# A change to a kernel

A Trainium2 kernel in raw Bass. Each change is traced through the code before it is run; then its result is given, and at the end why.

## The inputs

From the reference program:

~~~python
kernel_name = 'mk_gnn_ffn_d1_gnn_r8_61d928'
~~~

The reference program's inputs, by name, type and shape:

~~~text
x: float32 [6250, 256]
src: int32 [200000]
dst: int32 [200000]
L0_gnn_W1: float32 [256, 512]
L0_gnn_b1: float32 [512]
L0_gnn_W2: float32 [512, 256]
L0_gnn_b2: float32 [256]
L0_ffn_gate_w: float32 [256, 16]
L0_ffn_gate_b: float32 [16]
L0_ffn_w1: float32 [16, 256, 512]
L0_ffn_b1: float32 [16, 512]
L0_ffn_w2: float32 [16, 512, 256]
L0_ffn_b2: float32 [16, 256]
L0_ffn_gamma: float32 [256]
L0_ffn_beta: float32 [256]
~~~

## The kernel

This version passes the check below. Parts that the changes do not touch are left out, as marked.

~~~python
import concourse.bass as bass
from concourse import mybir
from contextlib import ExitStack
def prog(nc, x, src, dst, W1, b1, W2, b2, gate_w, gate_b, ew1, eb1, ew2, eb2, gamma, beta, out, list_d, off_d, slots_d, eo_d, xb_d, yn_d):
    fp32, fp16, i32 = mybir.dt.float32, mybir.dt.float16, mybir.dt.int32
    ALU, ACT, AX = mybir.AluOpType, mybir.ActivationFunctionType, mybir.AxisListType
    DS = bass.ds
    N, F = x.shape
    E = src.shape[0]
    HID = W1.shape[1]
    NP, NT = 125, 50
    BT = 4
    BN = BT * NP
    NS = -(-NT // BT)
    NB = NS * NT
    EC = E // NP
    C = 2048
    LEVELS = 7
    BASE = 128
    SENTINEL = (NB + 50 + BASE) << 16
    K = 3
    WIN = 128 * K
    LAST_START = 128 * C - WIN
    HH, HL = 21, 32
    HP = 400
    PIECES = EC // HP
    UP = 2.0 ** 11
    GU = 10
    OR = 5
    AR = 2
    HJ = 4
    EPS = 1e-5
    X, EH = ew1.shape[0], ew1.shape[2]
    KT = 2 * NT
    NCH = (KT * NP + X * 127) // 128
    HA = EH // 128
    GR = 5
    FH = F // 128
    LR = 4
    kept, kept2 = [], []
    ctx = ExitStack()
    with ctx:
        def sb(name, shape, dt):
            return ctx.enter_context(nc.sbuf_tensor(name, shape, dt))
        def sem(name):
            return ctx.enter_context(nc.semaphore(name))
        XN, XS = FH * NS * BN, NT * F
        arena = sb("arena", [128, XN + 2 * XS], fp32)
        xnT = arena[:, 0:XN].rearrange("p (a n) -> p a n", a=FH)
        x_sb = arena[0:NP, XN:XN + XS].rearrange("p (t f) -> p t f", t=NT)
        halves = arena[:, XN + XS:].bitcast(fp16).rearrange("p (a n) -> p a n", a=2)
        xh = halves[0:NP, 0, :].rearrange("p (t f) -> p t f", t=NT)
        xl = halves[0:NP, 1, :].rearrange("p (t f) -> p t f", t=NT)
        scratch = halves[0:NP, :, :].rearrange("p a n -> p (a n)").bitcast(i32)
        edges = [scratch[:, i * EC:(i + 1) * EC] for i in range(8)]
        srcs, dsts, ta, tb, tc, td, te, tf = edges
        hots = [m[0:NP, :, :].rearrange("p a n -> p (a n)").bitcast(fp16)[:, 0:(HH + HL) * HP]
                for m in (xnT, halves)]
        hot_hi = [h[:, 0:HH * HP].rearrange("p (g v j) -> p g v j", v=HH, j=HJ) for h in hots]
        hot_lo = [h[:, HH * HP:].rearrange("p (v j) -> p v j", j=HP) for h in hots]
        keys = [sb(f"keys{i}", [128, C], fp32) for i in range(2)]
        listed = sb("listed", [128, C, 2], fp32)
# ... lines 63 to 66 left out
        rown = sb("rown", [128, 1], i32)
        bit = sb("bit", [128, 1], i32)
        sign = sb("sign", [128, LEVELS + 1], fp32)
        toggle = sb("toggle", [128, LEVELS + 1], fp32)
        before = sb("before", [128, 128], fp32)
# ... lines 72 to 90 left out
        hst = rows[:, :, 0:FH * NP].rearrange("p u (a n) -> p u a n", a=FH)
        ohs = (listed[:, :, :].rearrange("p c w -> p (c w)").bitcast(fp16)[:, 0:OR * K * BN]
               .rearrange("p (o k n) -> p o k n", o=OR, k=K))
        small = sb("small", [128, OR * K * 64], fp32)
        ohd = small[:, :].bitcast(fp16).rearrange("p (o k n) -> p o k n", o=OR, k=K)
        zeros = small[:, 0:F]
        sqs = [small[:, 0:HID], rows[:, :, :].rearrange("p u n -> p (u n)")]
        atn = sb("atn", [NP, AR, BN], fp16)
        win = sb("win", [128, GU, K, 2], fp32)
        rel = sb("rel", [128, 2, K], fp32)
        firsts = sb("firsts", [128, NB], fp32)
        places = sb("places", [128, BN], fp16)
        wf = sb("wf", [128, FH, F], fp32)
        w1s = keys[0][:, 0:FH * HID].rearrange("p (a n) -> p a n", a=FH)
# ... lines 105 to 115 left out
        rnd = sb("rnd", [1, 8], i32)
        offrow = sb("offrow", [1, HH * HL], i32)
        yn = halves[0:NP, :, :].rearrange("p a n -> p (a n)").bitcast(fp32).rearrange("p (t f) -> p t f", t=NT)
        area = xnT[:, :, :].rearrange("p a n -> p (a n)")
        at = [0]
        def carve(n, rows=128):
            at[0] += n
            return area[0:rows, at[0] - n:at[0]]
# ... lines 124 to 133 left out
        WN = FH * EH + HA * F
# ... lines 135 to 166 left out
        erow = take(NCH, dt=i32)[0:1, :]
# ... lines 168 to 174 left out
        ps = ctx.enter_context(nc.psum_tensor("ps", [128, 8, 512], fp32))
# ... lines 176 to 182 left out
        s_const = sem("s_const")
# ... lines 184 to 186 left out
        s_cnt, s_base, s_mx, s_mxT, s_rounds = sem("s_cnt"), sem("s_base"), sem("s_mx"), sem("s_mxT"), sem("s_rounds")
# ... lines 188 to 190 left out
        s_listed, s_list, s_out = sem("s_listed"), sem("s_list"), sem("s_out")
        s_x, s_diag, s_folded = sem("s_x"), sem("s_diag"), sem("s_folded")
        s_var, s_std, s_ln = sem("s_var"), sem("s_std"), sem("s_ln")
        s_xs, s_hi, s_lo, s_lnT, s_lnE = sem("s_xs"), sem("s_hi"), sem("s_lo"), sem("s_lnT"), sem("s_lnE")
        s_win = [sem(f"s_win{u}") for u in range(GU)]
        s_winfree, s_rel, s_oh, s_built, s_at, s_main, s_agg = (
            sem(n) for n in ("s_winfree", "s_rel", "s_oh", "s_built", "s_at", "s_main", "s_agg"))
        s_started = sem("s_started")
        s_round, s_offnew, s_tabs = sem("s_round"), sem("s_offnew"), sem("s_tabs")
        s_w, s_w1T, s_w1Te, s_wf, s_wfe = sem("s_w"), sem("s_w1T"), sem("s_w1Te"), sem("s_wf"), sem("s_wfe")
# ... lines 201 to 217 left out
        s_used, s_y, s_v3, s_std3, s_sh3, s_norm, s_fin, s_xb = (
            sem(n) for n in ("s_used", "s_y", "s_v3", "s_std3", "s_sh3", "s_norm", "s_fin", "s_xb"))
        block = ctx.enter_context(nc.Block())
        @block.gpsimd
        def _(pool):
            nc.gpsimd.memset(ident[:, :], 0.0).then_inc(s_const, 1)
            nc.gpsimd.memset(zeros[:, :], 0.0).then_inc(s_z, 1)
            nc.gpsimd.memset(before[:, :], 1.0).then_inc(s_const, 1)
            pool.wait_ge(s_const, 2)
            nc.gpsimd.affine_select(out=ident[:, :], in_=ident[:, :], compare_op=ALU.not_equal, fill=1.0,
# ... lines 228 to 235 left out
            nc.gpsimd.affine_select(out=cube[:, :, :], in_=cube[:, :, :], compare_op=ALU.not_equal, fill=1.0,
                                    base=0, pattern=[[-HJ, HH], [-1, HJ]], channel_multiplier=1).then_inc(s_const, 1)
            nc.gpsimd.iota(places[:, :], pattern=[[1, BN]], base=0, channel_multiplier=0,
                           allow_small_or_imprecise_dtypes=True).then_inc(s_const, 1)
            nc.gpsimd.iota(firsts[:, :], pattern=[[512, NB]], base=512 * BASE, channel_multiplier=0,
                           allow_small_or_imprecise_dtypes=True).then_inc(s_const, 1)
            def low_half(t, u):
                pool.wait_ge(s_hi, t + 1)
                nc.gpsimd.tensor_tensor(xl[:, DS(t, 1), :].rearrange("p a f -> p (a f)"), xs[:, u, :],
                                        xh[:, DS(t, 1), :].rearrange("p a f -> p (a f)"), ALU.subtract).then_inc(s_lo, 1)
            with pool.Fori(0, NT - 1, 2) as t:
                for u in range(2):
                    low_half(t + u, u)
            nc.gpsimd.iota(eix[:, :], pattern=[[1, X]], base=0, channel_multiplier=0,
                           allow_small_or_imprecise_dtypes=True).then_inc(s_con2, 1)
            nc.gpsimd.iota(eix64[:, :], pattern=[[1, X]], base=64, channel_multiplier=0,
                           allow_small_or_imprecise_dtypes=True).then_inc(s_con2, 1)
            nc.gpsimd.tensor_copy(before16[:, :], before[0:NP, 0:NP]).then_inc(s_con2, 1)
            nc.gpsimd.memset(ones16[:, :], 1.0).then_inc(s_con2, 1)
            pool.wait_ge(s_gam, 32)
# ... lines 256 to 268 left out
            def store(j, u):
                pool.wait_ge(s_eo, j + 1 + LR)
                pool.dma_start(eo_d[DS(j * 128, 128), :], eo[:, u, :]).then_inc(s_store[u], 16)
# ... lines 272 to 286 left out
        def _(sp):
# ... lines 288 to 300 left out
            def weigh(w, e, lo):
                for a in range(2):
                    sp.wait_ge(s_sq, 2 * (lo + e) + a + 1)
                    sp.dma_start(sqs[a], w[DS(e, 1), a * w.shape[1] // 2:(a + 1) * w.shape[1] // 2, :].rearrange(
                        "e (p c) n -> p (e c n)", p=128)).then_inc(s_sqld[a], 16)
# ... lines 306 to 321 left out
                sp.dma_start(b1c[:, :], b1.rearrange("(a p) -> p a", p=128)).then_inc(s_w, 16)
            sp.dma_start(b2r[:, :], b2.rearrange("(a n) -> a n", a=1)).then_inc(s_w, 16)
            sp.wait_ge(s_rounds, 1)
            rounds = sp.value_load(rnd[0:1, 4:5], min_val=1, max_val=521)
            with sp.Fori(0, rounds) as r:
                sp.wait_ge(s_offnew, r + 1)
                sp.sem_inc(s_started, 1)
                with sp.Fori(0, NS * NT // GU) as g:
                    _, starts = nc.values_load_multi_w_load_instructions(
                        offrow[0:1, DS(g * GU, GU)], engines=[mybir.EngineType.SP], min_val=0, max_val=LAST_START)
                    for u in range(GU):
                        sp.wait_ge(s_winfree, (r * (NS * NT // GU) + g) * GU + u + 1)
                        sp.dma_start(win[:, u, :, :].rearrange("p k w -> p (k w)"),
                                     list_d[DS(starts[u], WIN), :].rearrange("(p k) w -> p (k w)", p=128)
                                     ).then_inc(s_win[u], 16)
                sp.drain().then_inc(s_round, 1)
            sp.wait_ge(s_hst, NT)
# ... lines 339 to 348 left out
            def stage_weights(e, u):
                sp.wait_ge(s_wlo, e + 1)
                sp.dma_start(staged[u][:, 0:FH * EH].rearrange("p (a n) -> p a n", a=FH),
                             ew1[DS(e, 1), :, :].rearrange("e (a p) n -> p (e a) n", p=128)).then_inc(s_stg[u], 16)
                sp.dma_start(staged[u][:, FH * EH:].rearrange("p (a n) -> p a n", a=HA),
                             ew2[DS(e, 1), :, :].rearrange("e (a p) n -> p (e a) n", p=128)).then_inc(s_stg[u], 16)
# ... lines 355 to 358 left out
            with sp.Fori(X // 2, X - 1, 2) as e:
                for u in range(2):
                    stage_weights(e + u, u)
            def load(j, u):
                e = sp.value_load(erow[0:1, DS(j, 1)], min_val=0, max_val=X - 1)
                sp.wait_ge(s_eo, j + 1)
                sp.sem_inc(s_started, 1)
                sp.dma_start(xr[:, u, :], slots_d[DS(j * 128, 128), :]).then_inc(s_xld[u], 16)
                sp.dma_start(wb2[:, u, :], eb2[DS(e, 1), :].to_broadcast([128, F])).then_inc(s_xld[u], 16)
            with sp.Fori(0, NCH - LR, LR) as j:
                for u in range(LR):
                    load(j + u, u)
            load(NCH - 1, 0)
            sp.wait_ge(s_ffn, NCH + 2)
            with sp.Fori(0, NT // GR) as g:
                sp.dma_start(yn[:, DS(g * GR, GR), :], yn_d.rearrange("(p t) f -> p t f", t=NT)[:, DS(g * GR, GR), :]
# ... lines 375 to 383 left out
        def _(dve):
            V = nc.vector
            chain = [0]
            def link(ins):
                chain[0] += 1
                ins.then_inc(s_chain, 1)
                dve.wait_ge(s_chain, chain[0])
            def after(ins):
                chain[0] += 1
                ins.then_inc(s_chain, 1)
            def join():
                dve.wait_ge(s_chain, chain[0])
            V.memset(keys[0][:, :].bitcast(i32), SENTINEL).then_inc(s_chain, 1)
            chain[0] += 1
            dve.wait_ge(s_const, 11)
            for lv in range(LEVELS + 1):
                link(V.tensor_scalar(bit[:, :], rown[:, :], lv, 1, ALU.logical_shift_right, ALU.bitwise_and))
                link(V.tensor_scalar(sign[:, lv:lv + 1], bit[:, :], -2.0, 1.0, ALU.mult, ALU.add))
            link(V.tensor_tensor(toggle[:, 1:], sign[:, 0:LEVELS], sign[:, 1:], ALU.mult))
            def split(whole, quotient, rest, t1):
                link(V.tensor_scalar(t1, whole, 1, None, ALU.logical_shift_right))
                link(V.tensor_scalar(quotient, t1, 1311, None, ALU.mult))
                link(V.tensor_scalar(quotient, quotient, 15, None, ALU.logical_shift_right))
                link(V.scalar_tensor_tensor(rest, quotient, -NT, whole, ALU.mult, ALU.add))
            dve.wait_ge(s_dst, 16)
            split(dsts, ta, tb, tf)
            dve.wait_ge(s_src, 16)
            split(srcs, tc, td, tf)
            link(V.tensor_scalar(te, td, 3, None, ALU.bitwise_and))
            link(V.scalar_tensor_tensor(tc, te, NP, tc, ALU.mult, ALU.add))
            link(V.tensor_scalar(td, td, 2, None, ALU.logical_shift_right))
            link(V.scalar_tensor_tensor(td, td, NT, tb, ALU.mult, ALU.add))
            link(V.scalar_tensor_tensor(tc, tc, 128, ta, ALU.mult, ALU.add))
            after(V.tensor_scalar(ta, td, 5, None, ALU.logical_shift_right))
# ... lines 418 to 424 left out
            def digits_hot(q):
                if q >= 2:
                    dve.wait_ge(s_hist, q - 1)
                for v in range(HH):
                    V.tensor_scalar(hot_hi[q % 2][:, :, v, :], hi16[:, q * HP:(q + 1) * HP].rearrange("p (g j) -> p g j", j=HJ),
                                    float(v), None, ALU.is_equal)
                for v in range(HL):
                    last = V.tensor_scalar(hot_lo[q % 2][:, v, :], lo16[:, q * HP:(q + 1) * HP], float(v), None, ALU.is_equal)
                last.then_inc(s_hot, 1)
# ... lines 434 to 445 left out
            def factors(s_stat, s_root, scale):
                dve.wait_ge(s_root, 1)
                link(V.reciprocal(rstd[:, :], var[:, :]))
                link(V.tensor_tensor(shift[:, :], mean[:, :], rstd[:, :], ALU.mult))
                V.tensor_scalar(rstd[:, :], rstd[:, :], scale, None, ALU.mult).then_inc(s_stat, 1)
            def offsets():
# ... lines 452 to 465 left out
                V.tensor_scalar(offi[:, :], offf[:, :], psO, None, ALU.add).then_inc(s_offi, 1)
                link(V.tensor_reduce(rnd[:, 0:1], psM, AX.X, ALU.max))
                link(V.tensor_scalar(rnd[:, 1:2], rnd[:, 0:1], WIN - 1, None, ALU.add))
                link(V.tensor_scalar(rnd[:, 2:3], rnd[:, 1:2], 7, None, ALU.logical_shift_right))
                link(V.tensor_scalar(rnd[:, 3:4], rnd[:, 2:3], 683, None, ALU.mult))
                V.tensor_scalar(rnd[:, 4:5], rnd[:, 3:4], 11, None, ALU.logical_shift_right).then_inc(s_rounds, 1)
            digits_hot(0)
            digits_hot(1)
            state = [0]
# ... lines 475 to 492 left out
            def now():
                return keys[state[0]][:, :]
# ... lines 495 to 542 left out
            dve.wait_ge(s_offrow, 16)
            V.tensor_scalar(offrow[:, :], offrow[:, :], LAST_START, None, ALU.min).then_inc(s_offnew, 1)
            dve.wait_ge(s_rounds, 1)
            rounds = dve.value_load(rnd[0:1, 4:5], min_val=1, max_val=521)
            dve.sem_inc(s_winfree, GU)
            dve.wait_ge(s_list, 16)
            dve.wait_ge(s_sq, 4 * X + 3)
            with dve.Fori(0, rounds) as r:
                with dve.Fori(0, NS) as S:
                    with dve.Fori(0, NT // GU) as G:
                        b0 = (S * (NT // GU) + G) * GU
                        n0 = r * NB + b0
                        for u in range(GU):
                            dve.wait_ge(s_win[u], (r * (NB // GU) + S * (NT // GU) + G) * 16 + 16)
                            V.tensor_tensor(rel[:, u % 2, :], win[:, u, :, 0],
                                            firsts[:, DS(b0 + u, 1)].to_broadcast([128, K]), ALU.subtract).then_inc(s_rel, 1)
                            dve.wait_ge(s_built, n0 + u + 1)
                            for k in range(K):
                                V.tensor_scalar(ohd[:, u % OR, k, :], places[:, 0:128], win[:, u, k, 1:2], None, ALU.is_equal)
                            dve.wait_ge(s_rel, n0 + u + 1)
                            for k in range(K):
                                last = V.tensor_scalar(ohs[:, u % OR, k, :], places[:, :], rel[:, u % 2, k:k + 1], None, ALU.is_equal)
                            last.then_inc(s_oh, 1)
                            V.tensor_copy(bit[0:1, :], rown[0:1, :]).then_inc(s_winfree, 1)
                    dve.wait_ge(s_main, r * NB + S * NT + NT + AR)
                    V.scalar_tensor_tensor(xnT[:, :, DS(S * BN, BN)], ps[:, 2:4, 0:BN], 1.0 / UP,
                                           xnT[:, :, DS(S * BN, BN)], ALU.mult, ALU.add).then_inc(s_agg, 1)
                dve.wait_ge(s_round, r + 1)
                V.tensor_scalar(offrow[:, :], offrow[:, :], WIN, LAST_START, ALU.add, ALU.min).then_inc(s_offnew, 1)
            dve.wait_ge(s_w1T, 1)
            for a in range(HID // 128):
# ... lines 574 to 586 left out
            def evacuate(t, u, first=False):
                dve.wait_ge(s_ynT, t + 1)
                if not first:
                    dve.wait_ge(s_lg, t - 1)
                V.tensor_copy(ynT[:, u, :, :], ps[:, u, 0:FH * NP].rearrange("p (a n) -> p a n", a=FH)).then_inc(s_ynE, 1)
# ... lines 592 to 599 left out
            def over_tiles(a, n):
                return a.rearrange("p (t e) -> p t e", t=1).to_broadcast([NP, n, X])
            def over_experts(a):
                return a.rearrange("p (t e) -> p t e", e=1).to_broadcast([NP, NT, X])
# ... lines 604 to 711 left out
            def rows(t):
                return yn[:, DS(t, 1), :].rearrange("p a f -> p (a f)")
# ... lines 714 to 753 left out
        def _(act):
            A = nc.scalar
            act.sem_inc(s_sq, 2)
            act.wait_ge(s_var, 1)
            act.wait_ge(s_const, 11)
            A.activation(var[:, :], var[:, :], ACT.Sqrt, bias=eps[0:NP, :], scale=1.0 / F).then_inc(s_std, 1)
            act.wait_ge(s_ln, NT + 1)
            act.wait_ge(s_hist, PIECES)
            def normalise(t, u, first=False):
                if not first:
                    act.wait_ge(s_lnT, t - 1)
# ... lines 765 to 797 left out
            act.wait_ge(s_sqld[0], 16 * (2 * X + 1))
            A.activation(sqs[0][:, 0:X * HA], sqs[0][:, 0:X * HA], ACT.Square, accum_out=squares[:, 4 * X:]).then_inc(s_sq, 1)
            act.wait_ge(s_rounds, 1)
            rounds = act.value_load(rnd[0:1, 4:5], min_val=1, max_val=521)
            act.sem_inc(s_at, AR)
            with act.Fori(0, rounds) as r:
                with act.Fori(0, NB // GU) as g:
                    n0 = (r * (NB // GU) + g) * GU
                    for u in range(GU):
                        act.wait_ge(s_built, n0 + u + 1 + OR)
                        act.wait_ge(s_main, n0 + u + 1)
                        A.activation(atn[:, u % AR, :], ps[0:NP, u % AR, 0:BN], ACT.Copy).then_inc(s_at, 1)
            act.wait_ge(s_agg, rounds * NS + 1)
            def stage(t, u, first=False):
                if not first:
                    act.wait_ge(s_lin, t - 1)
                A.activation(hst[:, u, :, :], xnT[:, :, DS(t * NP, NP)], ACT.Copy).then_inc(s_hst, 1)
# ... lines 815 to 830 left out
            def high(e, u, pair):
                act.wait_ge(s_stg[u], pair * 32 + 32)
                for m, (a, b) in enumerate(((0, FH * EH), (FH * EH, WN))):
                    A.activation(wts[:, DS(e, 1), 0, a:b].rearrange("p e n -> p (e n)"), staged[u][:, a:b], ACT.Copy,
                                 scale=up2[:, m:m + 1]).then_inc(s_whi, 1)
            with act.Fori(0, X // 2) as g:
                for u in range(2):
                    high(g * 2 + u, u, g)
            def hidden(j, u):
                e = act.value_load(erow[0:1, DS(j, 1)], min_val=0, max_val=X - 1)
                act.wait_ge(s_ffn, j + 1)
                for m in range(2):
                    act.wait_ge(s_l1, j * HA + 2 * m + 2 + 2 * HA)
                    act.wait_ge(s_hl, 2 * j + m + 1)
                    for a in range(2 * m, 2 * m + 2):
                        A.activation(hs[:, u, a * 128:(a + 1) * 128], ps[:, 2 + 4 * u + m, (a % 2) * 128:(a % 2 + 1) * 128],
                                     ACT.Relu, bias=b1T[:, DS(e * HA + a, 1)], scale=back[:, 0:1]).then_inc(s_hs, 1)
                    part = slice(m * EH // 2, (m + 1) * EH // 2)
                    act.wait_ge(s_hs, 4 * j + 2 * m + 2)
                    A.activation(hT[:, u, 0, part], hs[:, u, part], ACT.Copy).then_inc(s_hh, 1)
            with act.Fori(0, NCH - 2, 2) as j:
                for u in range(2):
                    hidden(j + u, u)
            hidden(NCH - 1, 0)
            with act.Fori(0, NT // GR) as g:
                act.wait_ge(s_v3, g * 7 + 5)
                A.activation(var[:, DS(g * GR, GR)], var[:, DS(g * GR, GR)], ACT.Sqrt, bias=eps[0:NP, :], scale=1.0 / F).then_inc(s_std3, 1)
# ... lines 858 to 862 left out
        def _(pe):
            T = nc.tensor
            HG = 10
            def count(q, g, start, stop):
                return T.matmul(psH.rearrange("p (j l) -> p j l", j=HJ),
                                hot_hi[q % 2][:, DS(g, 1), :, :].rearrange("p g v j -> p (g v j)"),
                                hot_lo[q % 2][:, :, DS(g * HJ, HJ)].rearrange("p v j -> p j v"), start=start, stop=stop)
# ... lines 870 to 878 left out
                for j in range(steps - HG, steps):
                    last = count(q, j, False, q == PIECES - 1 and j == steps - 1)
                last.then_inc(s_hist, 1)
            pe.wait_ge(s_const, 11)
            pe.wait_ge(s_diag, 1)
            T.matmul(psC, fold[:, :], diag[:, :], start=True, stop=True).then_inc(s_folded, 1)
            pe.wait_ge(s_cnt, 1)
            T.matmul(psO, before[0:HH, 0:HH], incl[:, HL - 1:HL], start=True, stop=True)
# ... lines 887 to 915 left out
            pe.wait_ge(s_lo, NT)
            pe.wait_ge(s_listed, 2)
            pe.wait_ge(s_rounds, 1)
            rounds = pe.value_load(rnd[0:1, 4:5], min_val=1, max_val=521)
            pe.sem_inc(s_built, OR)
            pe.sem_inc(s_main, AR)
            pe.sem_inc(s_agg, 1)
            def build(n, u):
                pe.wait_ge(s_oh, n + 1)
                pe.wait_ge(s_at, n + 1)
                for k in range(K):
                    last = T.matmul(ps[0:NP, u % AR, 0:BN], ohd[:, u % OR, k, 0:NP], ohs[:, u % OR, k, :],
                                    start=k == 0, stop=k == K - 1)
                last.then_inc(s_built, 1)
            def add(n, D, u, start, stop):
                pe.wait_ge(s_at, n + 1 + AR)
                for a in range(FH):
                    for h, half in enumerate((xh, xl)):
                        last = T.matmul(ps[:, 2 + a, 0:BN],
                                        half[:, DS(D, 1), a * 128:(a + 1) * 128].rearrange("p a f -> p (a f)"),
                                        atn[:, u % AR, :], start=start and h == 0, stop=stop and h == 1)
                last.then_inc(s_main, 1)
            with pe.Fori(0, rounds) as r:
                with pe.Fori(0, NS) as S:
                    n = r * NB + S * NT
                    build(n, 0)
                    for u in range(1, GU):
                        build(n + u, u)
                        if u == 1:
                            pe.wait_ge(s_agg, r * NS + S + 1)
                        add(n + u - 1, u - 1, u - 1, u == 1, False)
                    with pe.Fori(GU, NT - GU + 1, GU) as D:
                        for u in range(GU):
                            build(n + D + u, u)
                            add(n + D + (u - 1), D + (u - 1), (u - 1) % GU, False, False)
                    add(n + NT - 1, NT - 1, (NT - 1) % GU, False, True)
            pe.wait_ge(s_w, 64)
            for a in range(HID // 128):
                for f in range(FH):
# ... lines 955 to 963 left out
                last = T.matmul(ps[0:1, 7, 0:F], b1c[:, a:a + 1], w2s[:, a, :], start=a == 0, stop=a == HID // 128 - 1)
            last.then_inc(s_wf, 1)
            pe.wait_ge(s_wfe, 1)
            pe.wait_ge(s_agg, rounds * NS + 1)
            def linear(t, u, first=False):
                pe.wait_ge(s_hst, t + 1)
                if not first:
                    pe.wait_ge(s_x1, t - 1)
                for a in range(FH):
                    T.matmul(ps[0:NP, u, 0:F], hst[:, u, a, :], wf[:, a, :], start=a == 0, stop=False)
                T.matmul(ps[0:NP, u, 0:F], ones[0:1, 0:NP], brow[:, :], start=False, stop=True).then_inc(s_lin, 1)
# ... lines 975 to 1012 left out
            def chunk_T(u, turn):
                pe.wait_ge(s_xld[u], turn * 32 + 32)
                for a in range(FH):
                    last = T.transpose(ps[:, u % 2, a * 128:(a + 1) * 128], xr[:, u, a * 128:(a + 1) * 128], ident[:, :])
                last.then_inc(s_ct, 1)
            PARTS = ((0, 0), (0, 1), (1, 0))
            def up(j, u):
                e = pe.value_load(erow[0:1, DS(j, 1)], min_val=0, max_val=X - 1)
                pe.wait_ge(s_xl, j + 1)
                for m in range(HA):
                    steps = [(a, w, x) for a in range(FH) for w, x in PARTS]
                    for n, (a, w, x) in enumerate(steps):
                        last = T.matmul(ps[:, 2 + 4 * u + m // 2, (m % 2) * 128:(m % 2 + 1) * 128],
                                        wts[:, DS(e, 1), w, a * EH + m * 128:a * EH + (m + 1) * 128].rearrange("p e n -> p (e n)"),
                                        xT[:, u, x, a, :], start=n == 0, stop=n == len(steps) - 1)
                    last.then_inc(s_l1, 1)
            def down(j, u):
                e = pe.value_load(erow[0:1, DS(j, 1)], min_val=0, max_val=X - 1)
                pe.wait_ge(s_eo, j + 1 + LR - 2)
                for m in range(HA):
                    if m % 2 == 0:
                        pe.wait_ge(s_hl, 2 * j + m // 2 + 1 + 4)
                    for w, h in PARTS:
                        last = T.matmul(ps[:, 4 + u, 0:F], hT[:, u, h, m * 128:(m + 1) * 128],
                                        wts[:, DS(e, 1), w, FH * EH + m * F:FH * EH + (m + 1) * F].rearrange("p e n -> p (e n)"),
                                        start=m == 0 and w == h == 0, stop=m == HA - 1 and w == 1)
                last.then_inc(s_ffn, 1)
            chunk_T(0, 0)
            chunk_T(1, 0)
            up(0, 0)
            with pe.Fori(0, (NCH - 2) // LR) as g:
                for u in range(LR):
                    chunk_T((u + 2) % LR, g + (u + 2) // LR)
                    up(g * LR + u + 1, (u + 1) % 2)
                    down(g * LR + u, u % 2)
            for j in range((NCH - 2) // LR * LR, NCH):
                if j + 2 < NCH:
                    chunk_T((j + 2) % LR, (j + 2) // LR)
                if j + 1 < NCH:
                    up(j + 1, (j + 1) % 2)
                down(j, j % 2)
_INS = ['x', 'src', 'dst', 'L0_gnn_W1', 'L0_gnn_b1', 'L0_gnn_W2', 'L0_gnn_b2', 'L0_ffn_gate_w', 'L0_ffn_gate_b',
        'L0_ffn_w1', 'L0_ffn_b1', 'L0_ffn_w2', 'L0_ffn_b2', 'L0_ffn_gamma', 'L0_ffn_beta']
_OUTS = [((6250, 256), 'float32')]
def kernel(**inputs):
# ... lines 1058 to 1063 left out
    for name in _INS:
        a = _np.ascontiguousarray(inputs[name])
        arrays[f"in_{name}_dram"] = a
        args.append(nc.dram_tensor(f"in_{name}_dram", a.shape, _mybir.dt.from_np(a.dtype), kind="ExternalInput").ap())
    for i, (shape, dtype) in enumerate(_OUTS):
        dt = _mybir.dt.from_np(_np.dtype(dtype))
        outs.append(nc.dram_tensor(f"out_{i}_dram", shape, dt, kind="ExternalOutput").ap())
    list_d = nc.dram_tensor("list_d", (262144, 2), _mybir.dt.float32, kind="Internal").ap()
    off_d = nc.dram_tensor("off_d", (672,), _mybir.dt.int32, kind="Internal").ap()
    slots_d = nc.dram_tensor("slots_d", (113 * 128, 256), _mybir.dt.float32, kind="Internal").ap()
    eo_d = nc.dram_tensor("eo_d", (113 * 128, 256), _mybir.dt.float32, kind="Internal").ap()
    xb_d = nc.dram_tensor("xb_d", (6250, 256), _mybir.dt.float32, kind="Internal").ap()
    yn_d = nc.dram_tensor("yn_d", (6250, 256), _mybir.dt.float32, kind="Internal").ap()
# ... lines 1077 to 1080 left out
~~~

## The check

Each version is built for the chip and then run in the instruction-level simulator with its race detector on. The run must end, and the outputs must be finite and agree with the reference within bounds. A version can fail by a data race, a semaphore race, a deadlock, NaN or inf, wrong values, a read of memory that it has not written, or a refusal by the build. The simulator fills memory that was never written with NaN and refuses most reads of bytes that still belong to an earlier tile. The race detector takes semaphore waits and drains, with what follows from them, as order. Queue order serves between TensorE's matmuls and transposes, except in the row-tile case below; on another engine it does not order a compute instruction's write after an earlier compute instruction's read, whatever the distance. It also counts as data races, when nothing orders them, two engines on one PSUM bank and 32-partition quadrant, reads included; two matmuls from different row tiles of one tiling mode into one bank and quadrant; and two Pool instructions in which different Q7 cores both read or both write the same 16 partitions, the cores being counted from each operand's start partition. A wait on an engine's compute instruction covers its earlier compute instructions. Most reads of SBUF or PSUM bytes last written under another tensor's name are refused, padding included.

## Change 1, to the kernel above

~~~diff
--- before.py
+++ after.py
@@ -9,19 +9,18 @@
     E = src.shape[0]
     HID = W1.shape[1]
     NP, NT = 125, 50
-    BT = 4
-    BN = BT * NP
-    NS = -(-NT // BT)
+    BN = 314
+    NS = -(-N // BN)
     NB = NS * NT
     EC = E // NP
     C = 2048
     LEVELS = 7
     BASE = 128
     SENTINEL = (NB + 50 + BASE) << 16
-    K = 3
+    K = 2
     WIN = 128 * K
     LAST_START = 128 * C - WIN
-    HH, HL = 21, 32
+    HH, HL = 32, 32
     HP = 400
     PIECES = EC // HP
     UP = 2.0 ** 11
@@ -44,9 +43,9 @@
             return ctx.enter_context(nc.sbuf_tensor(name, shape, dt))
         def sem(name):
             return ctx.enter_context(nc.semaphore(name))
-        XN, XS = FH * NS * BN, NT * F
+        XN, XS = 13056, NT * F
         arena = sb("arena", [128, XN + 2 * XS], fp32)
-        xnT = arena[:, 0:XN].rearrange("p (a n) -> p a n", a=FH)
+        xnT = arena[:, 0:FH * NS * BN].rearrange("p (a n) -> p a n", a=FH)
         x_sb = arena[0:NP, XN:XN + XS].rearrange("p (t f) -> p t f", t=NT)
         halves = arena[:, XN + XS:].bitcast(fp16).rearrange("p (a n) -> p a n", a=2)
         xh = halves[0:NP, 0, :].rearrange("p (t f) -> p t f", t=NT)
@@ -54,8 +53,7 @@
         scratch = halves[0:NP, :, :].rearrange("p a n -> p (a n)").bitcast(i32)
         edges = [scratch[:, i * EC:(i + 1) * EC] for i in range(8)]
         srcs, dsts, ta, tb, tc, td, te, tf = edges
-        hots = [m[0:NP, :, :].rearrange("p a n -> p (a n)").bitcast(fp16)[:, 0:(HH + HL) * HP]
-                for m in (xnT, halves)]
+        hots = [arena[0:NP, at:at + (HH + HL) * HP // 2].bitcast(fp16) for at in (0, XN + XS)]
         hot_hi = [h[:, 0:HH * HP].rearrange("p (g v j) -> p g v j", v=HH, j=HJ) for h in hots]
         hot_lo = [h[:, HH * HP:].rearrange("p (v j) -> p v j", j=HP) for h in hots]
         keys = [sb(f"keys{i}", [128, C], fp32) for i in range(2)]
@@ -91,14 +89,13 @@
         hst = rows[:, :, 0:FH * NP].rearrange("p u (a n) -> p u a n", a=FH)
         ohs = (listed[:, :, :].rearrange("p c w -> p (c w)").bitcast(fp16)[:, 0:OR * K * BN]
                .rearrange("p (o k n) -> p o k n", o=OR, k=K))
-        small = sb("small", [128, OR * K * 64], fp32)
-        ohd = small[:, :].bitcast(fp16).rearrange("p (o k n) -> p o k n", o=OR, k=K)
+        small = sb("small", [128, 832], fp32)
+        ohd = small[:, 0:OR * K * 64].bitcast(fp16).rearrange("p (o k n) -> p o k n", o=OR, k=K)
         zeros = small[:, 0:F]
         sqs = [small[:, 0:HID], rows[:, :, :].rearrange("p u n -> p (u n)")]
         atn = sb("atn", [NP, AR, BN], fp16)
         win = sb("win", [128, GU, K, 2], fp32)
-        rel = sb("rel", [128, 2, K], fp32)
-        firsts = sb("firsts", [128, NB], fp32)
+        firsts = listed[:, :, :].rearrange("p c w -> p (c w)")[:, C:C + NB]
         places = sb("places", [128, BN], fp16)
         wf = sb("wf", [128, FH, F], fp32)
         w1s = keys[0][:, 0:FH * HID].rearrange("p (a n) -> p a n", a=FH)
@@ -116,7 +113,7 @@
         rnd = sb("rnd", [1, 8], i32)
         offrow = sb("offrow", [1, HH * HL], i32)
         yn = halves[0:NP, :, :].rearrange("p a n -> p (a n)").bitcast(fp32).rearrange("p (t f) -> p t f", t=NT)
-        area = xnT[:, :, :].rearrange("p a n -> p (a n)")
+        area = arena[:, 0:XN]
         at = [0]
         def carve(n, rows=128):
             at[0] += n
@@ -193,8 +190,8 @@
         s_var, s_std, s_ln = sem("s_var"), sem("s_std"), sem("s_ln")
         s_xs, s_hi, s_lo, s_lnT, s_lnE = sem("s_xs"), sem("s_hi"), sem("s_lo"), sem("s_lnT"), sem("s_lnE")
         s_win = [sem(f"s_win{u}") for u in range(GU)]
-        s_winfree, s_rel, s_oh, s_built, s_at, s_main, s_agg = (
-            sem(n) for n in ("s_winfree", "s_rel", "s_oh", "s_built", "s_at", "s_main", "s_agg"))
+        s_firsts, s_oh, s_built, s_at, s_main, s_agg = (
+            sem(n) for n in ("s_firsts", "s_oh", "s_built", "s_at", "s_main", "s_agg"))
         s_started = sem("s_started")
         s_round, s_offnew, s_tabs = sem("s_round"), sem("s_offnew"), sem("s_tabs")
         s_w, s_w1T, s_w1Te, s_wf, s_wfe = sem("s_w"), sem("s_w1T"), sem("s_w1Te"), sem("s_wf"), sem("s_wfe")
@@ -218,6 +215,10 @@
         s_used, s_y, s_v3, s_std3, s_sh3, s_norm, s_fin, s_xb = (
             sem(n) for n in ("s_used", "s_y", "s_v3", "s_std3", "s_sh3", "s_norm", "s_fin", "s_xb"))
         block = ctx.enter_context(nc.Block())
+        def experts(j, count, engine):
+            _, values = nc.values_load_multi_w_load_instructions(
+                erow[0:1, DS(j, count)], engines=[engine], min_val=0, max_val=X - 1)
+            return values
         @block.gpsimd
         def _(pool):
             nc.gpsimd.memset(ident[:, :], 0.0).then_inc(s_const, 1)
@@ -237,8 +238,6 @@
                                     base=0, pattern=[[-HJ, HH], [-1, HJ]], channel_multiplier=1).then_inc(s_const, 1)
             nc.gpsimd.iota(places[:, :], pattern=[[1, BN]], base=0, channel_multiplier=0,
                            allow_small_or_imprecise_dtypes=True).then_inc(s_const, 1)
-            nc.gpsimd.iota(firsts[:, :], pattern=[[512, NB]], base=512 * BASE, channel_multiplier=0,
-                           allow_small_or_imprecise_dtypes=True).then_inc(s_const, 1)
             def low_half(t, u):
                 pool.wait_ge(s_hi, t + 1)
                 nc.gpsimd.tensor_tensor(xl[:, DS(t, 1), :].rearrange("p a f -> p (a f)"), xs[:, u, :],
@@ -246,6 +245,9 @@
             with pool.Fori(0, NT - 1, 2) as t:
                 for u in range(2):
                     low_half(t + u, u)
+            pool.wait_ge(s_list, 16)
+            nc.gpsimd.iota(firsts, pattern=[[512, NB]], base=512 * BASE, channel_multiplier=0,
+                           allow_small_or_imprecise_dtypes=True).then_inc(s_firsts, 1)
             nc.gpsimd.iota(eix[:, :], pattern=[[1, X]], base=0, channel_multiplier=0,
                            allow_small_or_imprecise_dtypes=True).then_inc(s_con2, 1)
             nc.gpsimd.iota(eix64[:, :], pattern=[[1, X]], base=64, channel_multiplier=0,
@@ -322,7 +324,7 @@
                 sp.dma_start(b1c[:, :], b1.rearrange("(a p) -> p a", p=128)).then_inc(s_w, 16)
             sp.dma_start(b2r[:, :], b2.rearrange("(a n) -> a n", a=1)).then_inc(s_w, 16)
             sp.wait_ge(s_rounds, 1)
-            rounds = sp.value_load(rnd[0:1, 4:5], min_val=1, max_val=521)
+            rounds = sp.value_load(rnd[0:1, 4:5], min_val=1, max_val=E // WIN + 1)
             with sp.Fori(0, rounds) as r:
                 sp.wait_ge(s_offnew, r + 1)
                 sp.sem_inc(s_started, 1)
@@ -330,7 +332,7 @@
                     _, starts = nc.values_load_multi_w_load_instructions(
                         offrow[0:1, DS(g * GU, GU)], engines=[mybir.EngineType.SP], min_val=0, max_val=LAST_START)
                     for u in range(GU):
-                        sp.wait_ge(s_winfree, (r * (NS * NT // GU) + g) * GU + u + 1)
+                        sp.wait_ge(s_oh, (r * (NS * NT // GU) + g) * GU + u + 1)
                         sp.dma_start(win[:, u, :, :].rearrange("p k w -> p (k w)"),
                                      list_d[DS(starts[u], WIN), :].rearrange("(p k) w -> p (k w)", p=128)
                                      ).then_inc(s_win[u], 16)
@@ -359,16 +361,16 @@
             with sp.Fori(X // 2, X - 1, 2) as e:
                 for u in range(2):
                     stage_weights(e + u, u)
-            def load(j, u):
-                e = sp.value_load(erow[0:1, DS(j, 1)], min_val=0, max_val=X - 1)
+            def load(j, u, e):
                 sp.wait_ge(s_eo, j + 1)
                 sp.sem_inc(s_started, 1)
                 sp.dma_start(xr[:, u, :], slots_d[DS(j * 128, 128), :]).then_inc(s_xld[u], 16)
                 sp.dma_start(wb2[:, u, :], eb2[DS(e, 1), :].to_broadcast([128, F])).then_inc(s_xld[u], 16)
             with sp.Fori(0, NCH - LR, LR) as j:
+                es = experts(j, LR, mybir.EngineType.SP)
                 for u in range(LR):
-                    load(j + u, u)
-            load(NCH - 1, 0)
+                    load(j + u, u, es[u])
+            load(NCH - 1, 0, experts(NCH - 1, 1, mybir.EngineType.SP)[0])
             sp.wait_ge(s_ffn, NCH + 2)
             with sp.Fori(0, NT // GR) as g:
                 sp.dma_start(yn[:, DS(g * GR, GR), :], yn_d.rearrange("(p t) f -> p t f", t=NT)[:, DS(g * GR, GR), :]
@@ -395,7 +397,7 @@
                 dve.wait_ge(s_chain, chain[0])
             V.memset(keys[0][:, :].bitcast(i32), SENTINEL).then_inc(s_chain, 1)
             chain[0] += 1
-            dve.wait_ge(s_const, 11)
+            dve.wait_ge(s_const, 10)
             for lv in range(LEVELS + 1):
                 link(V.tensor_scalar(bit[:, :], rown[:, :], lv, 1, ALU.logical_shift_right, ALU.bitwise_and))
                 link(V.tensor_scalar(sign[:, lv:lv + 1], bit[:, :], -2.0, 1.0, ALU.mult, ALU.add))
@@ -409,9 +411,11 @@
             split(dsts, ta, tb, tf)
             dve.wait_ge(s_src, 16)
             split(srcs, tc, td, tf)
-            link(V.tensor_scalar(te, td, 3, None, ALU.bitwise_and))
-            link(V.scalar_tensor_tensor(tc, te, NP, tc, ALU.mult, ALU.add))
-            link(V.tensor_scalar(td, td, 2, None, ALU.logical_shift_right))
+            link(V.scalar_tensor_tensor(tc, td, NP, tc, ALU.mult, ALU.add))
+            link(V.tensor_scalar(te, tc, 1, None, ALU.logical_shift_right))
+            link(V.tensor_scalar(td, te, 1670, None, ALU.mult))
+            link(V.tensor_scalar(td, td, 18, None, ALU.logical_shift_right))
+            link(V.scalar_tensor_tensor(tc, td, -BN, tc, ALU.mult, ALU.add))
             link(V.scalar_tensor_tensor(td, td, NT, tb, ALU.mult, ALU.add))
             link(V.scalar_tensor_tensor(tc, tc, 128, ta, ALU.mult, ALU.add))
             after(V.tensor_scalar(ta, td, 5, None, ALU.logical_shift_right))
@@ -466,9 +470,7 @@
                 V.tensor_scalar(offi[:, :], offf[:, :], psO, None, ALU.add).then_inc(s_offi, 1)
                 link(V.tensor_reduce(rnd[:, 0:1], psM, AX.X, ALU.max))
                 link(V.tensor_scalar(rnd[:, 1:2], rnd[:, 0:1], WIN - 1, None, ALU.add))
-                link(V.tensor_scalar(rnd[:, 2:3], rnd[:, 1:2], 7, None, ALU.logical_shift_right))
-                link(V.tensor_scalar(rnd[:, 3:4], rnd[:, 2:3], 683, None, ALU.mult))
-                V.tensor_scalar(rnd[:, 4:5], rnd[:, 3:4], 11, None, ALU.logical_shift_right).then_inc(s_rounds, 1)
+                V.tensor_scalar(rnd[:, 4:5], rnd[:, 1:2], 8, None, ALU.logical_shift_right).then_inc(s_rounds, 1)
             digits_hot(0)
             digits_hot(1)
             state = [0]
@@ -543,30 +545,28 @@
             dve.wait_ge(s_offrow, 16)
             V.tensor_scalar(offrow[:, :], offrow[:, :], LAST_START, None, ALU.min).then_inc(s_offnew, 1)
             dve.wait_ge(s_rounds, 1)
-            rounds = dve.value_load(rnd[0:1, 4:5], min_val=1, max_val=521)
-            dve.sem_inc(s_winfree, GU)
+            rounds = dve.value_load(rnd[0:1, 4:5], min_val=1, max_val=E // WIN + 1)
+            dve.sem_inc(s_oh, GU)
             dve.wait_ge(s_list, 16)
+            dve.wait_ge(s_firsts, 1)
             dve.wait_ge(s_sq, 4 * X + 3)
             with dve.Fori(0, rounds) as r:
-                with dve.Fori(0, NS) as S:
-                    with dve.Fori(0, NT // GU) as G:
-                        b0 = (S * (NT // GU) + G) * GU
-                        n0 = r * NB + b0
-                        for u in range(GU):
-                            dve.wait_ge(s_win[u], (r * (NB // GU) + S * (NT // GU) + G) * 16 + 16)
-                            V.tensor_tensor(rel[:, u % 2, :], win[:, u, :, 0],
-                                            firsts[:, DS(b0 + u, 1)].to_broadcast([128, K]), ALU.subtract).then_inc(s_rel, 1)
-                            dve.wait_ge(s_built, n0 + u + 1)
-                            for k in range(K):
-                                V.tensor_scalar(ohd[:, u % OR, k, :], places[:, 0:128], win[:, u, k, 1:2], None, ALU.is_equal)
-                            dve.wait_ge(s_rel, n0 + u + 1)
-                            for k in range(K):
-                                last = V.tensor_scalar(ohs[:, u % OR, k, :], places[:, :], rel[:, u % 2, k:k + 1], None, ALU.is_equal)
-                            last.then_inc(s_oh, 1)
-                            V.tensor_copy(bit[0:1, :], rown[0:1, :]).then_inc(s_winfree, 1)
-                    dve.wait_ge(s_main, r * NB + S * NT + NT + AR)
-                    V.scalar_tensor_tensor(xnT[:, :, DS(S * BN, BN)], ps[:, 2:4, 0:BN], 1.0 / UP,
-                                           xnT[:, :, DS(S * BN, BN)], ALU.mult, ALU.add).then_inc(s_agg, 1)
+                with dve.Fori(0, NS - 1, 2) as S:
+                    for h in range(2):
+                        with dve.Fori(0, NT // GU) as G:
+                            g = (S + h) * (NT // GU) + G
+                            for u in range(GU):
+                                dve.wait_ge(s_win[u], (r * (NB // GU) + g) * 16 + 16)
+                                dve.wait_ge(s_built, r * NB + g * GU + u + 1)
+                                for k in range(K):
+                                    V.tensor_scalar(ohd[:, u % OR, k, :], places[:, 0:128], win[:, u, k, 1:2], None, ALU.is_equal)
+                                for k in range(K):
+                                    last = V.tensor_scalar(ohs[:, u % OR, k, :], places[:, :], firsts[:, DS(g * GU + u, 1)],
+                                                           win[:, u, k, 0:1], ALU.add, ALU.is_equal)
+                                last.then_inc(s_oh, 1)
+                        dve.wait_ge(s_main, r * NB + (S + h) * NT + NT + AR)
+                        V.scalar_tensor_tensor(xnT[:, :, DS((S + h) * BN, BN)], ps[:, 2 + 2 * h:4 + 2 * h, 0:BN], 1.0 / UP,
+                                               xnT[:, :, DS((S + h) * BN, BN)], ALU.mult, ALU.add).then_inc(s_agg, 1)
                 dve.wait_ge(s_round, r + 1)
                 V.tensor_scalar(offrow[:, :], offrow[:, :], WIN, LAST_START, ALU.add, ALU.min).then_inc(s_offnew, 1)
             dve.wait_ge(s_w1T, 1)
@@ -755,7 +755,7 @@
             A = nc.scalar
             act.sem_inc(s_sq, 2)
             act.wait_ge(s_var, 1)
-            act.wait_ge(s_const, 11)
+            act.wait_ge(s_const, 10)
             A.activation(var[:, :], var[:, :], ACT.Sqrt, bias=eps[0:NP, :], scale=1.0 / F).then_inc(s_std, 1)
             act.wait_ge(s_ln, NT + 1)
             act.wait_ge(s_hist, PIECES)
@@ -798,7 +798,7 @@
             act.wait_ge(s_sqld[0], 16 * (2 * X + 1))
             A.activation(sqs[0][:, 0:X * HA], sqs[0][:, 0:X * HA], ACT.Square, accum_out=squares[:, 4 * X:]).then_inc(s_sq, 1)
             act.wait_ge(s_rounds, 1)
-            rounds = act.value_load(rnd[0:1, 4:5], min_val=1, max_val=521)
+            rounds = act.value_load(rnd[0:1, 4:5], min_val=1, max_val=E // WIN + 1)
             act.sem_inc(s_at, AR)
             with act.Fori(0, rounds) as r:
                 with act.Fori(0, NB // GU) as g:
@@ -807,7 +807,7 @@
                         act.wait_ge(s_built, n0 + u + 1 + OR)
                         act.wait_ge(s_main, n0 + u + 1)
                         A.activation(atn[:, u % AR, :], ps[0:NP, u % AR, 0:BN], ACT.Copy).then_inc(s_at, 1)
-            act.wait_ge(s_agg, rounds * NS + 1)
+            act.wait_ge(s_agg, rounds * NS + 2)
             def stage(t, u, first=False):
                 if not first:
                     act.wait_ge(s_lin, t - 1)
@@ -836,8 +836,7 @@
             with act.Fori(0, X // 2) as g:
                 for u in range(2):
                     high(g * 2 + u, u, g)
-            def hidden(j, u):
-                e = act.value_load(erow[0:1, DS(j, 1)], min_val=0, max_val=X - 1)
+            def hidden(j, u, e):
                 act.wait_ge(s_ffn, j + 1)
                 for m in range(2):
                     act.wait_ge(s_l1, j * HA + 2 * m + 2 + 2 * HA)
@@ -848,10 +847,11 @@
                     part = slice(m * EH // 2, (m + 1) * EH // 2)
                     act.wait_ge(s_hs, 4 * j + 2 * m + 2)
                     A.activation(hT[:, u, 0, part], hs[:, u, part], ACT.Copy).then_inc(s_hh, 1)
-            with act.Fori(0, NCH - 2, 2) as j:
-                for u in range(2):
-                    hidden(j + u, u)
-            hidden(NCH - 1, 0)
+            with act.Fori(0, NCH - LR, LR) as j:
+                es = experts(j, LR, mybir.EngineType.Activation)
+                for u in range(LR):
+                    hidden(j + u, u % 2, es[u])
+            hidden(NCH - 1, 0, experts(NCH - 1, 1, mybir.EngineType.Activation)[0])
             with act.Fori(0, NT // GR) as g:
                 act.wait_ge(s_v3, g * 7 + 5)
                 A.activation(var[:, DS(g * GR, GR)], var[:, DS(g * GR, GR)], ACT.Sqrt, bias=eps[0:NP, :], scale=1.0 / F).then_inc(s_std3, 1)
@@ -879,7 +879,7 @@
                 for j in range(steps - HG, steps):
                     last = count(q, j, False, q == PIECES - 1 and j == steps - 1)
                 last.then_inc(s_hist, 1)
-            pe.wait_ge(s_const, 11)
+            pe.wait_ge(s_const, 10)
             pe.wait_ge(s_diag, 1)
             T.matmul(psC, fold[:, :], diag[:, :], start=True, stop=True).then_inc(s_folded, 1)
             pe.wait_ge(s_cnt, 1)
@@ -916,39 +916,42 @@
             pe.wait_ge(s_lo, NT)
             pe.wait_ge(s_listed, 2)
             pe.wait_ge(s_rounds, 1)
-            rounds = pe.value_load(rnd[0:1, 4:5], min_val=1, max_val=521)
+            rounds = pe.value_load(rnd[0:1, 4:5], min_val=1, max_val=E // WIN + 1)
             pe.sem_inc(s_built, OR)
             pe.sem_inc(s_main, AR)
-            pe.sem_inc(s_agg, 1)
+            pe.sem_inc(s_agg, 2)
             def build(n, u):
-                pe.wait_ge(s_oh, n + 1)
+                pe.wait_ge(s_oh, n + 1 + GU)
                 pe.wait_ge(s_at, n + 1)
                 for k in range(K):
                     last = T.matmul(ps[0:NP, u % AR, 0:BN], ohd[:, u % OR, k, 0:NP], ohs[:, u % OR, k, :],
                                     start=k == 0, stop=k == K - 1)
                 last.then_inc(s_built, 1)
-            def add(n, D, u, start, stop):
+            def add(n, D, u, bank, start, stop):
                 pe.wait_ge(s_at, n + 1 + AR)
                 for a in range(FH):
                     for h, half in enumerate((xh, xl)):
-                        last = T.matmul(ps[:, 2 + a, 0:BN],
+                        last = T.matmul(ps[:, bank + a, 0:BN],
                                         half[:, DS(D, 1), a * 128:(a + 1) * 128].rearrange("p a f -> p (a f)"),
                                         atn[:, u % AR, :], start=start and h == 0, stop=stop and h == 1)
                 last.then_inc(s_main, 1)
             with pe.Fori(0, rounds) as r:
-                with pe.Fori(0, NS) as S:
-                    n = r * NB + S * NT
-                    build(n, 0)
-                    for u in range(1, GU):
-                        build(n + u, u)
-                        if u == 1:
-                            pe.wait_ge(s_agg, r * NS + S + 1)
-                        add(n + u - 1, u - 1, u - 1, u == 1, False)
-                    with pe.Fori(GU, NT - GU + 1, GU) as D:
-                        for u in range(GU):
-                            build(n + D + u, u)
-                            add(n + D + (u - 1), D + (u - 1), (u - 1) % GU, False, False)
-                    add(n + NT - 1, NT - 1, (NT - 1) % GU, False, True)
+                with pe.Fori(0, NS - 1, 2) as S:
+                    for h in range(2):
+                        bank = 2 + 2 * h
+                        n = r * NB + (S + h) * NT
+                        build(n, 0)
+                        for u in range(1, GU):
+                            build(n + u, u)
+                            if u == 1:
+                                pe.wait_ge(s_agg, r * NS + S + h + 1)
+                            add(n + u - 1, u - 1, u - 1, bank, u == 1, False)
+                        with pe.Fori(GU, NT - GU + 1, GU) as D:
+                            for u in range(GU):
+                                build(n + D + u, u)
+                                add(n + D + (u - 1), D + (u - 1), (u - 1) % GU, bank, False, False)
+                        add(n + NT - 1, NT - 1, (NT - 1) % GU, bank, False, True)
+            pe.wait_ge(s_agg, rounds * NS + 2)
             pe.wait_ge(s_w, 64)
             for a in range(HID // 128):
                 for f in range(FH):
@@ -964,7 +967,6 @@
                 last = T.matmul(ps[0:1, 7, 0:F], b1c[:, a:a + 1], w2s[:, a, :], start=a == 0, stop=a == HID // 128 - 1)
             last.then_inc(s_wf, 1)
             pe.wait_ge(s_wfe, 1)
-            pe.wait_ge(s_agg, rounds * NS + 1)
             def linear(t, u, first=False):
                 pe.wait_ge(s_hst, t + 1)
                 if not first:
@@ -1016,8 +1018,7 @@
                     last = T.transpose(ps[:, u % 2, a * 128:(a + 1) * 128], xr[:, u, a * 128:(a + 1) * 128], ident[:, :])
                 last.then_inc(s_ct, 1)
             PARTS = ((0, 0), (0, 1), (1, 0))
-            def up(j, u):
-                e = pe.value_load(erow[0:1, DS(j, 1)], min_val=0, max_val=X - 1)
+            def up(j, u, e):
                 pe.wait_ge(s_xl, j + 1)
                 for m in range(HA):
                     steps = [(a, w, x) for a in range(FH) for w, x in PARTS]
@@ -1026,8 +1027,7 @@
                                         wts[:, DS(e, 1), w, a * EH + m * 128:a * EH + (m + 1) * 128].rearrange("p e n -> p (e n)"),
                                         xT[:, u, x, a, :], start=n == 0, stop=n == len(steps) - 1)
                     last.then_inc(s_l1, 1)
-            def down(j, u):
-                e = pe.value_load(erow[0:1, DS(j, 1)], min_val=0, max_val=X - 1)
+            def down(j, u, e):
                 pe.wait_ge(s_eo, j + 1 + LR - 2)
                 for m in range(HA):
                     if m % 2 == 0:
@@ -1039,18 +1039,21 @@
                 last.then_inc(s_ffn, 1)
             chunk_T(0, 0)
             chunk_T(1, 0)
-            up(0, 0)
+            up(0, 0, experts(0, 1, mybir.EngineType.PE)[0])
             with pe.Fori(0, (NCH - 2) // LR) as g:
+                es = experts(g * LR, LR + 1, mybir.EngineType.PE)
                 for u in range(LR):
                     chunk_T((u + 2) % LR, g + (u + 2) // LR)
-                    up(g * LR + u + 1, (u + 1) % 2)
-                    down(g * LR + u, u % 2)
-            for j in range((NCH - 2) // LR * LR, NCH):
+                    up(g * LR + u + 1, (u + 1) % 2, es[u + 1])
+                    down(g * LR + u, u % 2, es[u])
+            rest = (NCH - 2) // LR * LR
+            es = experts(rest, NCH - rest, mybir.EngineType.PE)
+            for j in range(rest, NCH):
                 if j + 2 < NCH:
                     chunk_T((j + 2) % LR, (j + 2) // LR)
                 if j + 1 < NCH:
-                    up(j + 1, (j + 1) % 2)
-                down(j, j % 2)
+                    up(j + 1, (j + 1) % 2, es[j + 1 - rest])
+                down(j, j % 2, es[j - rest])
 _INS = ['x', 'src', 'dst', 'L0_gnn_W1', 'L0_gnn_b1', 'L0_gnn_W2', 'L0_gnn_b2', 'L0_ffn_gate_w', 'L0_ffn_gate_b',
         'L0_ffn_w1', 'L0_ffn_b1', 'L0_ffn_w2', 'L0_ffn_b2', 'L0_ffn_gamma', 'L0_ffn_beta']
 _OUTS = [((6250, 256), 'float32')]
@@ -1069,7 +1072,7 @@
         dt = _mybir.dt.from_np(_np.dtype(dtype))
         outs.append(nc.dram_tensor(f"out_{i}_dram", shape, dt, kind="ExternalOutput").ap())
     list_d = nc.dram_tensor("list_d", (262144, 2), _mybir.dt.float32, kind="Internal").ap()
-    off_d = nc.dram_tensor("off_d", (672,), _mybir.dt.int32, kind="Internal").ap()
+    off_d = nc.dram_tensor("off_d", (1024,), _mybir.dt.int32, kind="Internal").ap()
     slots_d = nc.dram_tensor("slots_d", (113 * 128, 256), _mybir.dt.float32, kind="Internal").ap()
     eo_d = nc.dram_tensor("eo_d", (113 * 128, 256), _mybir.dt.float32, kind="Internal").ap()
     xb_d = nc.dram_tensor("xb_d", (6250, 256), _mybir.dt.float32, kind="Internal").ap()
~~~

### Trace

1. Diff inventory.
- Constants: `BN` 500→314, `NS`, `NB`, `K` 3→2, `HH` 21→32.
- Arena: `XN` fixed at 13056, `xnT` narrower; `hots` and `area` taken from the arena.
- `small` becomes 832 words; `firsts` moves into `listed`; `rel` goes.
- Semaphores: `s_winfree` and `s_rel` go, `s_firsts` comes.
- `experts` is added. Pool drops one `s_const` increment and writes `firsts` after `s_list`.
- SP waits on `s_oh`; `load` takes `e`.
- DVE: key arithmetic, rounds formula, fused one-hot loop, alternating PSUM banks.
- ACT: `s_agg` target, `hidden` regrouped by four.
- PE: `build`, `add` with `bank`, moved `s_agg` wait, `up`/`down` values. `off_d` becomes 1024.

2. Sizes. N = 6250, so NS = 20 and NB = 1000. `E // 384 + 1` was 521 and PIECES*400*125 = E, so E = 200000 and EC = 1600. NT//GU = 5 and NB//GU = 100, both whole. `Fori(0, 19, 2)` gives S = 0..18, ten trips with two halves: 20 blocks.

3. Does the division by 314 hold? Column c = td*125 + tc reaches 6249; te = c>>1 reaches 3124. The product 3124*1670 = 5,217,080 is below 2^24. Since 1670*157 = 262190, 46 above 2^18, each te = 157k lands at k or above. At te = 157k-1 the value is 262144k + 46k - 1670, below k*2^18 for k up to 36. The quotient is exact through 19. The remainder is at most 313, and 313*128+124 = 40188 fits under 16 bits. The bucket is at most 999, so its high digit is at most 31: HH = 32 is enough, and 32*32 = 1024 matches `offrow` and `off_d`.

4. Histogram storage: (32+32)*400 fp16 = 12800 words. At 0 it ends before `x_sb` at 13056; at XN+XS it ends exactly at the arena end. It now covers `tf` (words 11200..12799), formerly spared. Are old reads of `tf` ordered? The visible uses are in `split`, each followed by `link`, whose wait closes them. The omitted lines 418 to 424 cannot be judged. The `count` stationary is 32*4 = 128 columns, just at the array's limit; the moving side is 128.

5. `xnT` padding: the last block reads columns 6250..6279. The earlier version also read padding past 6250, and its initialisation is in omitted code. Those columns do not feed nodes: `stage` reads t*125 up to 6249. Nothing printed makes them uninitialised now, and the second half's padding at 12530..12559 lies inside the first histogram area on partitions 0..124 only. The other partitions depend on the same unseen initialisation.

6. `firsts` occupies words 2048..3047 of `listed`. `ohs` uses 5*2*314 = 3140 fp16 = 1570 words, so they are disjoint. Pool waits `s_list, 16`, so the list DMA has finished reading; DVE waits `s_firsts, 1` before reading. Can Pool's wait deadlock? The list is fed by the DVE sort, and `s_lo`, on which other engines wait, Pool has served already. No printed producer of the list waits on `s_con2`. The dropped increment agrees with the three printed waits at 10.

7. Fused comparison: `places + firsts == win`. The largest `firsts` is 512*(128+999) = 577024, exact in fp32; places up to 313 are exact fp16. The next bucket differs by 512, above 313, so no false match. The two pointer scalars are both fp32 and so share a dtype, as the Trainium skill's page "DVE: scalar operands, raw-bit mode, write accounting and state across instructions" demands. Sentinel bucket 1050+128 lies above everything. Removing `rel` also removes its read-after-write, so the `s_rel` wait has no remaining duty.

8. Window recycling. DVE seeds `s_oh` with 10. For n = 0..9 SP passes at once. At n = 10 it needs 11: one-hot 0 is complete, including its last window read. At n = 19999 it needs 20000, i.e. 19990 completed. PE's `n + 1 + GU` needs exactly one-hot n. DVE's `s_built >= n+1` with seed 5 means build n-5 is complete, and slots repeat by 5. `s_win[u]` expects (100r+g)*16+16, one DMA per group. These close; the seed is needed before either consumer can progress wrongly, and it precedes the loop in DVE order.

9. Rounds: (m+255)>>8 is ceil(m/256). `max_val` 782 covers E. LAST_START = 261888 is beyond 200000 entries, so clamped windows reread only sentinels.

10. PSUM. Block s uses banks 2,3 or 4,5. PE waits `s_agg >= s+1` with seed 2 (global s): blocks through s-2 are evacuated. For s = 0, 1 it passes; s = 2 needs block 0; s = 19 needs block 17. DVE waits for `s_main` = 50(s+1)+2, all adds of block s, then reads the right pair. PE may write only the other pair meanwhile. The Trainium skill's page "PSUM — Partial Sum Buffer" makes bank and quadrant the conflict unit, so this separation suffices.

11. Are banks 4,5 still read by older work at the first add? That add follows a real `s_oh` increment (after all earlier DVE work) and `s_at >= 3`, the first ACT copy, after earlier ACT work. Closed. After the loop PE now waits `rounds*NS + 2` before the weight transposes, so every bank is evacuated; ACT's staging has the same total. No cycle: the final aggregations need only adds already issued.

12. `xnT` read-modify-write across rounds: waiting for block s's adds implies PE passed its `s_agg` wait, hence aggregation s-2 is complete; the same block is 20 back. `offrow` is chained through `s_offnew` and `s_round`.

13. Expert values: NCH = 113. SP and ACT loops run j = 0..108 step 4, covering 0..111, then 112; `u % 2` matches the old parity. PE has 27 trips, the last loading 104..108; rest = 108 loads 108..112, indices up to 4. `erow` loads are not earlier than the first old load except by moving past in-loop waits, and the table was already read then. Ten values at once were already loaded on SP.

14. Space: `firsts` -2600, `small` -512, `atn` -744, `places` -372, `win` -80, `rel` -24, against `offrow` +1408, arena +224, and some histogram tiles: net shrinkage. `ohd` needs 640 of 832 words. `sqs[0]` needs HID words: its half-weight DMA matches the 512 columns of `rows`, so 512 fit.

15. Weighing. No printed line yields a fault. The riskiest new access is the read of `firsts` inside `listed`, closed by `pool.wait_ge(s_list, 16)` and `dve.wait_ge(s_firsts, 1)`; next is the alternating PSUM pair, closed by the seed of 2. Residual doubt lies in omitted users of HH, `small` and `tf`. The forecast is a pass.

Verdict before the run: it passes the check (chance of passing: 80 in 100).

### Result

The version passed the check.

## Why change 1 passed

A near version failed with a data race:

~~~text
PsumBankConflict: PSUM bank conflict (core 0): DVE READ(ps) and the earlier PE WRITE(ps) both use PSUM bank 4, partitions 0-31, and nothing orders them: the earlier instruction is PE instruction #6731 and engine DVE is only synchronized with PE instructions through #6727.
Prior Instruction I-7220 :  PE Matmult out=[dt.float32@ps_set+2432:[[4096, 128], [1, 128]]] in=[dt.float32@ident_set:[[128, 128], [1, 128]], dt.float32@keys0_set+640:[[2048, 128], [1, 128]]] start_tensor_calc=True stop_tensor_calc=True is_transpose=True tile_size=(128, 128) tile_position=(0, 0) 
[cut]
~~~

From that version to this one:

~~~diff
--- before.py
+++ after.py
@@ -952,4 +952,5 @@
                                 add(n + D + (u - 1), D + (u - 1), (u - 1) % GU, bank, False, False)
                         add(n + NT - 1, NT - 1, (NT - 1) % GU, bank, False, True)
+            pe.wait_ge(s_agg, rounds * NS + 2)
             pe.wait_ge(s_w, 64)
             for a in range(HID // 128):
@@ -967,5 +968,4 @@
             last.then_inc(s_wf, 1)
             pe.wait_ge(s_wfe, 1)
-            pe.wait_ge(s_agg, rounds * NS + 2)
             def linear(t, u, first=False):
                 pe.wait_ge(s_hst, t + 1)
~~~

The place most easily broken is the end of the aggregation loop. `ps[:, 2 + 2 * h:4 + 2 * h, 0:BN]` makes the last block, S + h = 19, sit in banks 4 and 5, and DVE reads them there. PE leaves the loop after its last `add` and goes on to the W1 transposes.

The near version waited on `s_agg` only after `pe.wait_ge(s_wfe, 1)`. Its message names a PE transpose writing `ps_set+2432`: 2432 - 2048 = 384, so column 384 of bank 4. PE #6731 was not ordered with a DVE read of that bank. The read is likely the last `V.scalar_tensor_tensor`; the cut message does not name it.

Here `pe.wait_ge(s_agg, rounds * NS + 2)` stands before the transposes. The seed is 2 and each round adds 20, so the wait is met only when every aggregation has completed.

In the kernel before the change DVE read `ps[:, 2:4, 0:BN]`, banks 2 and 3 only. That likely kept bank 4 free for the transposes, although `s_agg` was awaited late; their lines are left out.

The deciding rule, two engines on one bank and quadrant need an order, is in the check, the message and the Trainium skill's PSUM page.

The trace in hindsight. The forecast was right. Step 11 decided it: after the loop PE waits `rounds*NS + 2` "before the weight transposes, so every bank is evacuated". Step 10 gave the seed of 2 its meaning inside the loop. One sentence of step 10 is too narrow: while DVE reads one accumulator pair, PE may write the other pair and also, through `build`, banks 0 and 1 (`ps[0:NP, u % AR, 0:BN]`). Those are not the banks DVE reads, so its conclusion stands. Step 14's "so 512 fit" takes the width of `rows` from a line that is not printed; `HID` is 512 by the printed shape of `L0_gnn_W1`, and `small` has 832 words. Steps 4 and 5 leave other users of `tf` and the initialisation of the padding to left-out lines, and step 15 adds unseen users of `HH` and `small`. The pass settles those doubts for the simulator and these inputs; it settles nothing about the chip.

To carry over. When a loop's accumulators are spread over more PSUM banks, check the first writes after the loop against the last readers of the added banks, and check that the wait for those readers comes before those writes.
